# A change to a kernel

A Trainium2 kernel in raw Bass. Each change is traced through the code before it is run; then its result is given, and at the end why.

## The inputs

The reference program's inputs, by name, type and shape:

~~~text
x: float32 [64, 64, 128]
ctx_512: float32 [64, 64, 64]
itok_BxS2xS_0_7: int32 [64, 64, 64]
L0_attn_W_in: float32 [128, 256]
L0_attn_conv_x_w: float32 [128, 1, 4]
L0_attn_conv_x_b: float32 [128]
L0_attn_conv_z_w: float32 [128, 1, 4]
L0_attn_conv_z_b: float32 [128]
L0_attn_W_q: float32 [128, 96]
L0_attn_W_k: float32 [128, 96]
L0_attn_W_v: float32 [128, 192]
L0_attn_W_g: float32 [128, 192]
L0_attn_W_gk: float32 [128, 4]
L0_attn_W_b: float32 [128, 4]
L0_attn_b_b: float32 [4]
L0_attn_A_log: float32 [4]
L0_attn_dt_bias: float32 [4]
L0_attn_g_norm_w: float32 [48]
L0_attn_W_so: float32 [192, 128]
L0_attn_W_out: float32 [256, 128]
L0_xattn_ln1_g: float32 [128]
L0_xattn_ln1_b: float32 [128]
L0_xattn_ln2_g: float32 [128]
L0_xattn_ln2_b: float32 [128]
L0_xattn_a1_wq: float32 [16, 128, 32]
L0_xattn_a1_wk: float32 [16, 128, 32]
L0_xattn_a1_wv: float32 [16, 128, 32]
L0_xattn_a1_li1_w: float32 [512, 128]
L0_xattn_a1_li1_b: float32 [128]
L0_xattn_a1_lnx_g: float32 [128]
L0_xattn_a1_lnx_b: float32 [128]
L0_xattn_a1_lny_g: float32 [128]
L0_xattn_a1_lny_b: float32 [128]
L0_xattn_a1_ln3_g: float32 [128]
L0_xattn_a1_ln3_b: float32 [128]
L0_xattn_a1_li2_w: float32 [128, 512]
L0_xattn_a1_li2_b: float32 [512]
L0_xattn_a1_li3_w: float32 [512, 128]
L0_xattn_a1_li3_b: float32 [128]
L0_xattn_a2_wq: float32 [16, 128, 32]
L0_xattn_a2_wk: float32 [16, 64, 32]
L0_xattn_a2_wv: float32 [16, 64, 32]
L0_xattn_a2_li1_w: float32 [512, 128]
L0_xattn_a2_li1_b: float32 [128]
L0_xattn_a2_lnx_g: float32 [128]
L0_xattn_a2_lnx_b: float32 [128]
L0_xattn_a2_lny_g: float32 [64]
L0_xattn_a2_lny_b: float32 [64]
L0_xattn_a2_ln3_g: float32 [128]
L0_xattn_a2_ln3_b: float32 [128]
L0_xattn_a2_li2_w: float32 [128, 512]
L0_xattn_a2_li2_b: float32 [512]
L0_xattn_a2_li3_w: float32 [512, 128]
L0_xattn_a2_li3_b: float32 [128]
L0_ffn_in_proj_w: float32 [384, 128]
L0_ffn_in_proj_b: float32 [384]
L0_ffn_out_w: float32 [128, 128]
L0_ffn_out_b: float32 [128]
L0_ffn_gate_w: float32 [8, 128]
L0_ffn_gate_b: float32 [8]
L0_ffn_w1: float32 [8, 512, 128]
L0_ffn_b1: float32 [8, 512]
L0_ffn_w2: float32 [8, 128, 512]
L0_ffn_b2: float32 [8, 128]
L0_ffn_ln1_g: float32 [128]
L0_ffn_ln1_b: float32 [128]
L0_ffn_ln2_g: float32 [128]
L0_ffn_ln2_b: float32 [128]
L1_attn_w_qkv: float32 [128, 384]
L1_attn_w_out: float32 [128, 128]
L1_attn_b_out: float32 [128]
L1_xattn_proj_in: float32 [8, 256, 128]
L1_xattn_proj_out: float32 [8, 128, 256]
L1_ffn_Wg: float32 [128, 8]
L1_ffn_W1: float32 [8, 128, 512]
L1_ffn_b1: float32 [8, 512]
L1_ffn_W2: float32 [8, 512, 128]
L1_ffn_b2: float32 [8, 128]
~~~

## The kernel

This version passes the check below. Parts that the changes do not touch are left out, as marked.

~~~python
from contextlib import ExitStack
import numpy as np
import concourse.bass as bass
from concourse import mybir
F32 = mybir.dt.float32
I32 = mybir.dt.int32
ALU = mybir.AluOpType
ACT = mybir.ActivationFunctionType
AX = mybir.AxisListType.X
EPS = 1e-5
NEG = -1e30
NT = 2
W = 128 * NT
NB = 2 * NT
NG = 32 // NT
NS = 4
NP = 8 // NS
def delay(a, b):
    return 60 if a == b else 260 if b == "pe" else 200 if a == "pe" else 140
TL = 1
class Op:
    def __init__(self, eng, fn, waits, sem, ns):
        self.eng, self.fn, self.waits, self.sem, self.ns = eng, fn, waits, sem, ns
        self.used = False
        self.n = None
        self.t = None
class Queues:
    ENG = ("pe", "act", "dve", "pool", "sp")
    def __init__(self):
        self.q = {e: [] for e in self.ENG}
        self.part = {}
        self.slot = -1
    def put(self, eng, fn, *waits, sem=None, ns=150, table=None):
        flat = []
        def add(w):
            if w is None:
                return
            if isinstance(w, Op):
                w.used = True
                flat.append(w)
            else:
                for x in w:
                    add(x)
        add(waits)
        op = Op(eng, fn, flat, sem, ns)
        op.table = table
        self.part.setdefault((eng, self.slot), []).append(op)
        return op
    def merge(self):
        clock = {e: 0.0 for e in self.ENG}
        table = None
        at = {k: 0 for k in self.part}
        ready = {}
        left = sum(len(v) for v in self.part.values())
        while left:
            best = None
            for k, ops in self.part.items():
                if at[k] == len(ops):
                    continue
                if k not in ready:
                    t = 0.0
                    for w in ops[at[k]].waits:
                        if w.t is None:
                            t = None
                            break
                        t = max(t, w.t + delay(w.eng, k[0]))
                    if t is None:
                        continue
                    ready[k] = t
                start = max(clock[k[0]], ready[k])
                if best is None or (start, ready[k]) < best[0]:
                    best = ((start, ready[k]), k)
            (start, _), k = best
# ... lines 74 to 76 left out
            left -= 1
            if op.table is not None and op.table != table:
                table = op.table
                start += 1283
# ... lines 81 to 83 left out
    def number(self):
        for e in self.ENG:
            n = 0
            for op in self.q[e]:
                if op.sem is None and op.used:
                    n += 1
                    op.n = n
    def emit(self, eng, handle, sems):
        seen = {}
        for op in self.q[eng]:
            need = {}
            for w in op.waits:
                key = w.eng if w.sem is None else w.sem
                val = w.n if w.sem is None else 16
                if need.get(key, 0) < val:
                    need[key] = val
            for key, val in need.items():
                if seen.get(key, 0) < val:
                    seen[key] = val
                    handle.wait_ge(sems[key], val)
            ins = op.fn(handle)
            if op.sem is not None:
                ins.then_inc(sems[op.sem], 16)
            elif op.used:
                ins.then_inc(sems[eng], 1)
def columns(parts):
    at, out = 0, {}
    for name, n in parts:
        out[name] = (at, n)
        at += n
    return out, at
CST, CST_N = columns([
    ("ident", 128), ("le", 128), ("sl", 128), ("nm0", 128), ("nm1", 128), ("nm2", 128), ("nm3", 128), ("nn", 128),
    ("laterT", 64), ("causal", 64), ("m32", 4), ("m8", 16), ("m24", 4), ("tri", 64), ("half", 1), ("one", 1), ("eids", 8),
])
COL, COL_N = columns([
    ("cxw", 4), ("cxb", 1), ("czw", 4), ("czb", 1),
    ("a1_xg", 1), ("a1_xb", 1), ("a1_yg", 1), ("a1_yb", 1), ("a1_3g", 1), ("a1_3b", 1), ("a1_li2b", 4),
    ("a2_xg", 1), ("a2_xb", 1), ("a2_yg", 1), ("a2_yb", 1), ("a2_3g", 1), ("a2_3b", 1), ("a2_li2b", 4),
    ("ipb", 2), ("f_b1", 32), ("g_b1", 32), ("f_b2", 128), ("g_b2", 128),
])
ROW, ROW_N = columns([
    ("ln1g", 128), ("ln1b", 128), ("a1_li1b", 128), ("a1_li3b", 128), ("ln2g", 128), ("ln2b", 128),
    ("a2_li1b", 128), ("a2_li3b", 128), ("vb", 128), ("outb", 128), ("f1g", 128), ("f1b", 128), ("f2g", 128), ("f2b", 128),
    ("bout", 128), ("gnw", 48), ("dtb", 8), ("alog", 4), ("gateb", 8),
])
WA, WA_N = columns([
    ("win", 256), ("wtm", 584), ("wso", 256), ("wout", 256),
    ("a1_wq", 512), ("a1_wk", 512), ("a1_wv", 512), ("a1_li1", 512), ("a1_li2", 512), ("a1_li3", 512),
    ("a2_wq", 512), ("a2_wk", 512), ("a2_wv", 512), ("a2_li1", 512), ("a2_li2", 512), ("a2_li3", 512),
])
WS, WS_N = columns([("ip", 384), ("fo", 128), ("fg", 8), ("qkv", 384), ("lo", 128), ("wg", 8)])
WM_N = 8192
WX_N = 4096
def build(nc, x, ctx, itok, cst, col, row, wa, ws, wf, wx, wl, out):
    Q = Queues()
    put = Q.put
    es = ExitStack()
    with es:
        def sb(name, cols, dt=F32):
            return es.enter_context(nc.sbuf_tensor(name, [128, cols], dt))
        X = sb("X", 32 * 128)
# ... lines 146 to 151 left out
        EA = sb("EA", 4)
        AR_N = 35200
        AR = sb("AR", AR_N)
        PS = es.enter_context(nc.psum_tensor("PS", [128, 8, 512], F32))
        names = list(Queues.ENG)
        dma_names = []
        def c(name, a=0, b=None):
            o, n = CST[name]
            return Cs[:, o + a:o + (n if b is None else b)]
        def cl(name, j=0):
            o, n = COL[name]
            return Cl[:, o + j:o + j + 1]
        def rw(name):
            o, n = ROW[name]
            return Rw[:, o:o + n]
        def w_a(name):
            o, n = WA[name]
            return R0[:, o:o + n]
        def w_s(name):
            o, n = WS[name]
            return Wsm[:, o:o + n]
        ID = c("ident")
        def dma(dst, src, *waits):
            name = f"d{len(dma_names)}"
            dma_names.append(name)
            return put("sp", lambda e: e.dma_start(dst, src), *waits, sem=name)
        def cost(eng, o):
            n = 1
            for d in o.shape[1:]:
                n *= d
            return {"act": 100 + 0.8 * n, "dve": 70 + 1.04 * n, "pool": 60 + 2.2 * n, "pools": 100 + 4.0 * n, "pow": 180 * n}[eng]
        def mm(o, l, r, start, stop, *w):
            return put("pe", lambda e: e.matmul(o, l, r, start=start, stop=stop), *w, ns=1.75 * max(int(np.prod(r.shape[1:])), 64))
        def tr(o, i, *w):
            n = i.shape[0]
            return put("pe", lambda e: e.transpose(o, i, ID[0:n, 0:n]), *w, ns=107)
        def act(o, i, f, *w, bias=0.0, scale=1.0):
            return put("act", lambda e: e.activation(o, i, f, bias=bias, scale=scale), *w, ns=cost("act", o) + (60 if not isinstance(scale, float) else 0),
                       table=f if f in (ACT.Exp, ACT.Silu, ACT.Gelu, ACT.Ln) else None)
        def tt(eng, o, a, b, op, *w):
            return put(eng, lambda e: e.tensor_tensor(o, a, b, op), *w, ns=cost("pow" if op == ALU.pow else eng, o))
        def ts(eng, o, a, s1, s2, op0, op1, *w):
            if op1 is None:
                return put(eng, lambda e: e.tensor_scalar(o, a, s1, None, op0), *w, ns=cost("pools" if eng == "pool" else eng, o))
            return put(eng, lambda e: e.tensor_scalar(o, a, s1, s2, op0, op1), *w, ns=cost("pools" if eng == "pool" else eng, o))
        def stt(o, a, s, b, op0, op1, *w):
            return put("dve", lambda e: e.scalar_tensor_tensor(out=o, in0=a, scalar=s, in1=b, op0=op0, op1=op1), *w, ns=cost("dve", o))
        def red(o, a, op, *w):
            return put("dve", lambda e: e.tensor_reduce(o, a, AX, op), *w, ns=cost("dve", a))
        def cp(eng, o, a, *w):
            if eng == "act":
                return act(o, a, ACT.Copy, *w)
            return put(eng, lambda e: e.tensor_copy(o, a), *w, ns=cost(eng, o))
        def bc(ap, dim, n):
            return ap.unsqueeze(dim).broadcast_to(list(ap.shape[:dim]) + [n] + list(ap.shape[dim:]))
        class Slot:
            def __init__(self, i):
                self.i = i
                self.turn = 0
                self.free = [[] for _ in range(NP)]
                self.end = []
                self.base, self.size = 0, 0
                self.at = 0
            def one(self):
                b = self.turn % NP
                self.turn += 1
                return b, PS[:, NP * self.i + b, :], self.free[b]
            def two(self):
                if self.turn % 2:
                    self.turn += 1
                b = self.turn % NP
                self.turn += 2
                p = NP * self.i + b
                return b, PS[:, p:p + 2, :].rearrange("p a n -> p (a n)"), self.free[b] + self.free[b + 1]
            def read(self, b, tok, n=1):
                for j in range(n):
                    self.free[b + j] = [tok] if isinstance(tok, Op) else list(tok)
            def reset(self):
                self.at = self.base
            def buf(self, n):
                a = self.at
                self.at += n
                assert self.at <= self.base + self.size, (self.at - self.base, self.size)
                return AR[:, a:a + n]
# ... lines 236 to 247 left out
        def stats(src, n, st, mv, rs, *w):
            last = []
            for t in range(n):
                a = put("dve", lambda e, t=t: e.bn_stats(st[:, t, :], src[:, t, :]), *w)
                last.append(a)
            ag = [put("dve", lambda e, t=t: e.bn_aggr(mv[:, t, :], st[:, t, :]), last[t]) for t in range(n)]
            a = ts("dve", rs, mv[:, :, 1], EPS, None, ALU.add, None, ag)
            half = c("half").broadcast_to([128, n])
            b = tt("pool", rs, rs, half, ALU.pow, a, t_cst)
            return ag[-1], b
        def norm(dst, src, n, mv, rs, *w, eng="dve"):
            return [ts(eng, dst[:, t, :], src[:, t, :], mv[:, t, 0:1], rs[:, t:t + 1], ALU.subtract, ALU.mult, *w)
                    for t in range(n)]
        def v3(ap, a):
            return ap.rearrange("p (a b) -> p a b", a=a)
        def flip(s, src, waits, outs):
# ... lines 264 to 266 left out
            for t in range(NT):
                last = tr(ps[0:n, 128 * t:128 * t + 128], src[:, t, :], fr, waits[t] if len(waits) == NT else waits, t_cst)
            done = []
            for eng, o, sc, bi, w in outs:
                if sc is None:
                    done.append(cp(eng, o, ps[0:n, :], last, w))
                elif eng == "act":
                    done.append(act(o, ps[0:n, :], ACT.Identity, last, w, t_col, done[-1:], bias=bi, scale=sc))
                else:
                    done.append(ts(eng, o, ps[0:n, :], sc, bi, ALU.mult, ALU.add, last, w, t_col, done[-1:]))
            s.read(b, done)
            return done
        class Small:
            def __init__(self, s):
                self.st = v3(s.buf(6 * NT), NT)
                self.mv = v3(s.buf(2 * NT), NT)
                self.rs = s.buf(NT)
        def quads(s, D, project, tail, qm, kF, V, v_done, B, oT, scale, mode):
            NA = 2 * NB
            qv = qm.rearrange("p (b j s) -> p b j s", b=NB, j=4)
            P, mx, sm, PT = B["P"], B["mx"], B["sm"], B["PT"]
            P3 = P.rearrange("p (a t) -> p a t", t=64)
            def scores(tok):
                b, S, fr = s.one()
                for i in range(NB):
                    for j in range(4):
                        p, h = j // 2, 64 * (j % 2)
                        last = mm(S[h:h + 64, p * W + i * 64:p * W + i * 64 + 64], qv[:, i, j, :],
                                  kF[:, 64 * i:64 * i + 64], True, True, fr, tok)
                B["qm_free"] = [last]
                return b, S, last
            nxt = scores(project(0))
            yield
            done = []
            for g in range(4):
                b, S, last = nxt
                S3 = S.rearrange("p (a t) -> p a t", t=64)
                if mode == "causal":
                    a = tt("dve", P3, S3, bc(c("causal"), 1, NA), ALU.add, last, B["P_free"])
                    s.read(b, a)
                    m = red(mx, P3, ALU.max, a, B["mx_free"])
                    a = tt("dve", P3, P3, bc(mx, 2, 64), ALU.subtract, m)
                else:
                    m = red(mx, S3, ALU.max, last, B["mx_free"])
                    a = tt("dve", P3, S3, bc(mx, 2, 64), ALU.subtract, m, B["P_free"])
                    s.read(b, a)
                B["mx_free"] = [a]
                e = act(P, P, ACT.Exp, a, scale=scale)
                yield
                if g < 3:
                    tok = project(g + 1)
                r = red(sm, P3, ALU.add, e, B["sm_free"])
                r = put("dve", lambda e_: e_.reciprocal(sm, sm), r, ns=119)
                yield
                b, T, fr = s.one()
                for i in range(NB):
                    last = tr(T[:, 128 * i:128 * i + 128], P[:, 128 * i:128 * i + 128], fr, e)
                B["P_free"] = [last, r]
                if mode == "later":
                    t0 = tt("dve", v3(PT, NA), v3(T, NA), bc(c("laterT"), 1, NA), ALU.mult, last, B["PT_free"])
                else:
                    t0 = cp("act", PT, T, last, B["PT_free"])
                s.read(b, t0)
                yield
                b, O, fr = s.one()
                for p in range(2):
                    for i in range(NT):
                        col0 = (i * 2 + p) * 4 * D
                        last = mm(O[:, col0:col0 + 4 * D], PT[:, p * W + i * 128:p * W + i * 128 + 128],
                                  V[:, i, :, (4 * g + 2 * p) * D:(4 * g + 2 * p + 2) * D], True, True, fr, t0, v_done)
                B["PT_free"] = [last]
                if g < 3:
                    nxt = scores(tok)
                h0 = 0 if D == 32 else 4 * g
                part = []
                for be in range(2):
                    for pi in range(2):
                        i0 = O[64 * pi:64 * pi + 64, 0:8 * NT * D].rearrange(
                            "p (i a e h d) -> p i a e h d", i=NT, a=2, e=2, h=2)[:, :, :, be, pi, :]
                        o0 = oT[64 * be:64 * be + 64, :, :].rearrange(
                            "p i (h d) -> p i h d", d=D)[:, :, h0 + pi:h0 + pi + 3:2, :]
                        r0 = sm[64 * pi:64 * pi + 64, :].rearrange("p (a i e) -> p i a e", a=2, i=NT)[:, :, :, be]
                        part.append(tt("dve", o0, i0, bc(r0, 3, D), ALU.mult, last, r, B["oT_free"]))
                s.read(b, part)
                B["sm_free"] = part
                B["o_done"] = part
                done += part
                if tail is not None:
                    tail(g)
                yield
            B["o_done"] = done
        def zero_half(V, *w):
            return [put("dve", lambda h, e=e: h.memset(V[64 * e:64 * e + 64, :, 1 - e, :], 0.0), *w, ns=500) for e in range(2)]
        def attn_bufs(s):
            return {"P": s.buf(2 * W), "mx": s.buf(2 * NB), "sm": s.buf(2 * NB), "PT": s.buf(2 * W),
                    "P_free": [], "mx_free": [], "sm_free": [], "PT_free": [], "qm_free": [], "oT_free": []}
        def mha(s, pf, xin, xin_done, xb, B, U, mode, ystuff):
            sm = U["small"]
            zx, zy = U["zx"], U["zy"]
            ag, rs = stats(xin, NT, sm.st, sm.mv, sm.rs, xin_done)
            yield
            nz = norm(U["z"], xin, NT, sm.mv, sm.rs, ag, rs)
            t_xb = tt("pool", xb, xin, bc(rw(pf + "_li1b"), 1, NT), ALU.add, xin_done, t_row, U["xb_free"])
            yield
            outs = [("act", zx, cl(pf + "_xg"), cl(pf + "_xb"), U["z_free"])]
            if ystuff is None:
                outs.append(("dve", zy, cl(pf + "_yg"), cl(pf + "_yb"), U["z_free"]))
            d = flip(s, U["z"], nz, outs)
            t_zx = d[0]
            if ystuff is None:
                t_zy = d[1]
                KY = 128
            else:
                yT, t_y = ystuff
                t_zy = flip(s, yT, t_y, [("act", zy[0:64, :], cl(pf + "_yg")[0:64], cl(pf + "_yb")[0:64], U["z_free"])])[0]
                KY = 64
            yield
            V = U["V"]
            v_done = []
            for t in range(NT):
                b, ps, fr = s.one()
                m = mm(ps, zy[0:KY, 128 * t:128 * t + 128], w_a(pf + "_wv")[0:KY, :], True, True, fr, t_zy, t_wa1)
                eng = "act" if t % 2 else "dve"
                part = [cp(eng, V[64 * e:64 * e + 64, t, e, :], ps[64 * e:64 * e + 64, :], m) for e in range(2)]
                v_done += part
                s.read(b, part)
            yield
            oF_done = []
            oT = U["oT"]
            def project(g):
                b, ps, fr = s.one()
                ps = ps[:, 0:W]
                m = mm(ps, w_a(pf + "_wq")[:, 128 * g:128 * g + 128], zx, True, True, fr, t_zx, t_wa1)
                qv = U["qm"].rearrange("p (b j s) -> p b j s", b=NB, j=4)
                q_done = []
                for j in range(4):
                    i0 = ps.rearrange("p (b s) -> p b s", b=NB)
                    if g % 2:
                        q_done.append(act(qv[:, :, j, :], i0, ACT.Copy, m, B["qm_free"], scale=c("m32", j, j + 1)))
                    else:
                        q_done.append(ts("dve", qv[:, :, j, :], i0, c("m32", j, j + 1), None, ALU.mult, None, m, B["qm_free"]))
                s.read(b, q_done)
                b, ps, fr = s.one()
                ps = ps[:, 0:W]
                m = mm(ps, w_a(pf + "_wk")[0:KY, 128 * g:128 * g + 128], zy[0:KY, :], True, True, fr, t_zy)
                k_done = cp("act", U["kF"], ps, m, B["qm_free"])
                s.read(b, k_done)
                return q_done, k_done
            def tail(g):
                b, ps, fr = s.one()
                for t in range(NT):
                    m = tr(ps[:, 128 * t:128 * t + 128], oT[:, t, :], fr, B["o_done"])
                B["oT_free"] = [m]
                oF_done.append(cp("act", U["oF"][:, W * g:W * g + W], ps[:, 0:W], m))
                s.read(b, oF_done[-1])
            yield from quads(s, 32, project, tail, U["qm"], U["kF"], V, [v_done, U["vz"]], B, oT, 32 ** -0.5, mode)
            b, ps, fr = s.one()
            for t in range(NT):
                for g in range(4):
                    m = mm(ps[:, 128 * t:128 * t + 128], U["oF"][:, W * g + 128 * t:W * g + 128 * t + 128],
                           w_a(pf + "_li1")[:, 128 * g:128 * g + 128], g == 0, g == 3, fr, oF_done)
            yield
# ... lines 429 to 438 left out
            yield
            h = U["oF"]
            h_done = []
            for f in range(4):
# ... lines 443 to 455 left out
        def delta(s, G):
# ... lines 457 to 460 left out
            xF = s.buf(W)
            pad = [v3(s.buf(NB * 68), NB) for _ in range(2)]
            cv = [s.buf(W) for _ in range(2)]
            qk = v3(s.buf(NT * 288), NT)
# ... lines 465 to 470 left out
            AT = [s.buf(512) for _ in range(TL)]
            MT = [s.buf(512) for _ in range(TL)]
            XX = [s.buf(512) for _ in range(TL)]
            XT = [s.buf(512) for _ in range(TL)]
            PP = [s.buf(512) for _ in range(TL)]
            ET = [s.buf(512) for _ in range(TL)]
            UU = [s.buf(192) for _ in range(TL)]
            RR = [s.buf(192) for _ in range(TL)]
            o = v3(s.buf(NT * 192), NT)
            sq = o
            sq_o = v3(km[:, 0:192 * NT], NT)
            oF = kq
            yF = cv[0]
            xi = Xv[:, NT * G:NT * G + NT, :]
# ... lines 485 to 495 left out
            for i in range(2):
                b, ps, fr = s.one()
                ps = ps[:, 0:W]
                m = mm(ps, w_a("win")[:, 128 * i:128 * i + 128], xF, True, True, fr, t_xF, t_wa0)
                ev = cp("act", pad[i][:, :, 1:65], ps.rearrange("p (b s) -> p b s", b=NB), m)
                s.read(b, ev)
                wn, bn = ("cxw", "cxb") if i == 0 else ("czw", "czb")
                o3 = v3(cv[i], NB)
                a = ts("dve", o3, pad[i][:, :, 0:64], cl(wn, 0), cl(bn), ALU.mult, ALU.add, ev, z0, t_col)
                for j in range(1, 4):
# ... lines 506 to 574 left out
            for half in range(NT // TL):
                tl = list(range(TL * half, TL * half + TL))
                T = {}
                for i, t in enumerate(tl):
                    GR = v3(PP[i], 4)
# ... lines 580 to 609 left out
                for lv in range(1, 4):
# ... lines 611 to 621 left out
                    for i, t in enumerate(tl):
# ... lines 623 to 630 left out
                        if lv < 3:
# ... lines 632 to 634 left out
                            for h in range(4):
                                m = tr(ps[:, 128 * h:128 * h + 128], XX[i][:, 128 * h:128 * h + 128], fr, T["x", i])
                            T["xt", i] = cp("act", XT[i], ps, m)
                            s.read(b, T["xt", i])
                        else:
# ... lines 640 to 645 left out
                for it in range(4):
                    for i, t in enumerate(tl):
                        src = bv[:, t, :] if it == 0 else RR[i]
                        b, ps, fr = s.one()
                        for h in range(4):
                            m = mm(ps[:, 48 * h:48 * h + 48], XT[i][:, 128 * h:128 * h + 128], src[:, 48 * h:48 * h + 48],
                                   True, True, fr, T["r", i], T["xt", i])
                        T["u", i] = cp("act", UU[i], ps[:, 0:192], m, ufree if it == 0 else T["um", i])
                        s.read(b, T["u", i])
                        T["rm", i] = m
# ... lines 656 to 667 left out
                for i, t in enumerate(tl):
                    b, ps, fr = s.one()
                    for h in range(4):
                        m = mm(ps[:, 48 * h:48 * h + 48], MT[i][:, 128 * h:128 * h + 128], UU[i][:, 48 * h:48 * h + 48],
                               True, True, fr, T["u", i], T["mm", i])
                    o_done.append(cp("act", o[:, t, :], ps[:, 0:192], m))
                    s.read(b, o_done[-1])
                ufree = list(o_done)
                yield
            a = tt("pool", sq_o, o, o, ALU.mult, o_done, t_kb)
            a = red(v3(rn[:, 0:4 * NT], NT), sq_o.rearrange("p t (h d) -> p t h d", d=48), ALU.add, a, t_kb)
            a = ts("dve", rn[:, 0:4 * NT], rn[:, 0:4 * NT], 1.0 / 48, EPS, ALU.mult, ALU.add, a)
            a = tt("pool", rn[:, 0:4 * NT], rn[:, 0:4 * NT], c("half").broadcast_to([128, 4 * NT]), ALU.pow, a)
            yield
            o16 = o.rearrange("p t (h d) -> p (t h) d", d=48)
# ... lines 683 to 687 left out
            for t in range(NT):
                m = tr(ps[:, 128 * t:128 * t + 128], o[:, t, 0:128], fr, a)
            f0 = cp("act", oF[:, 0:W], ps[:, 0:W], m)
            s.read(b, f0)
            b, ps, fr = s.one()
            for t in range(NT):
                m = tr(ps[0:64, 128 * t:128 * t + 128], o[:, t, 128:192], fr, a)
            f1 = cp("act", oF[0:64, W:2 * W], ps[0:64, 0:W], m)
            s.read(b, f1)
            yield
            b, ps, fr = s.one()
            ps = ps[:, 0:W]
            mm(ps, w_a("wso")[:, 0:128], oF[:, 0:W], True, False, fr, f0)
            m = mm(ps, w_a("wso")[0:64, 128:256], oF[0:64, W:2 * W], False, True, f1)
            y = cp("act", yF, ps, m, e_vg, e_qk)
            s.read(b, y)
            yield
# ... lines 705 to 707 left out
                m = mm(ps[:, 128 * t:128 * t + 128], cv[1][:, 128 * t:128 * t + 128], w_a("wout")[:, 128:256], False, True, s_done)
            a = tt("dve", xi, v3(ps[:, 0:W], NT), xi, ALU.add, m)
            s.read(b, a)
            xw[G] = [a]
            s.end = [a]
            yield
        def xattn(s, G):
            s.reset()
            end = s.end
            sm = Small(s)
            sm2 = Small(s)
            x1 = v3(s.buf(W), NT)
            x3 = v3(s.buf(W), NT)
            eT = v3(s.buf(64 * NT), NT)
            U = {"small": sm, "z": v3(s.buf(W), NT), "zx": s.buf(W), "zy": s.buf(W), "V": s.buf(1024 * NT).rearrange("p (t e n) -> p t e n", t=NT, e=2),
                 "qm": s.buf(4 * W), "kF": s.buf(W), "oT": v3(s.buf(W), NT), "oF": s.buf(4 * W),
                 "xo": v3(s.buf(W), NT), "z_free": [], "xb_free": [], "xo_free": []}
            xb = v3(s.buf(W), NT)
            B = attn_bufs(s)
            vz = zero_half(U["V"], end)
            xi = Xv[:, NT * G:NT * G + NT, :]
            t_e = dma(eT, ctx[W * G:W * (G + 1), :].rearrange("(t p) d -> p t d", p=128), end)
            ag, rs = stats(xi, NT, sm.st, sm.mv, sm.rs, xw[G], end)
            r2 = s.buf(NT)
            a = tt("pool", r2, sm.rs, sm.rs, ALU.mult, rs, end)
            a = tt("pool", r2, r2, sm.mv[:, :, 1], ALU.mult, a)
            a = ts("pool", r2, r2, EPS, None, ALU.add, None, a)
            a = tt("pool", r2, r2, c("half").broadcast_to([128, NT]), ALU.pow, a)
            a = tt("pool", sm.rs, sm.rs, r2, ALU.mult, a)
            yield
            nz = norm(x1, xi, NT, sm.mv, sm.rs, ag, a)
# ... lines 739 to 742 left out
            yield
            U["vz"] = vz
            yield from mha(s, "a1", x1, a, xb, B, U, "later", None)
            b, ps, m, t_r = U["res"]
# ... lines 747 to 762 left out
        def small_attn(s, src, src_done, wqkv, qb, kb, vb, mode, waits, N):
            qF, kF, V, qm, oT, B = N["qF"], N["kF"], N["V"], N["qm"], N["oT"], N["B"]
            b, ps, fr = s.one()
            ps = ps[:, 0:W]
            m = mm(ps, wqkv[:, 0:128], src, True, True, fr, src_done, waits)
            if qb is None:
                tq = cp("act", qF, ps, m)
            else:
                tq = act(qF, ps, ACT.Identity, m, bias=qb)
            s.read(b, tq)
            b, ps, fr = s.one()
            ps = ps[:, 0:W]
            m = mm(ps, wqkv[:, 128:256], src, True, True, fr, src_done)
            if kb is None:
                tk = cp("dve", kF, ps, m)
            else:
                tk = ts("dve", kF, ps, kb, None, ALU.add, None, m)
            s.read(b, tk)
            yield
            b, ps, fr = s.one()
            for t in range(NT):
                m = mm(ps[:, 128 * t:128 * t + 128], src[:, 128 * t:128 * t + 128], wqkv[:, 256:384], True, True, fr)
            tv = []
            for e in range(2):
                r = slice(64 * e, 64 * e + 64)
                if vb is None:
                    tv.append(cp("act", V[r, :, e, :], v3(ps[r, 0:W], NT), m))
                else:
                    tv.append(tt("dve", V[r, :, e, :], v3(ps[r, 0:W], NT), bc(vb[r], 1, NT), ALU.add, m))
            s.read(b, tv)
            tv = tv + N["vz"]
            yield
            def project(g):
                qv = qm.rearrange("p (b j s) -> p b j s", b=NB, j=4)
                qd = []
                for j in range(4):
                    i0 = qF.rearrange("p (b s) -> p b s", b=NB)
                    mk = c("m8", 4 * g + j, 4 * g + j + 1)
                    if j < 3:
                        qd.append(act(qv[:, :, j, :], i0, ACT.Copy, tq, B["qm_free"], scale=mk))
                    else:
                        qd.append(ts("dve", qv[:, :, j, :], i0, mk, None, ALU.mult, None, tq, B["qm_free"]))
                return qd, tk
            yield from quads(s, 8, project, None, qm, kF, V, tv, B, oT, N["scale"], mode)
            done = B["o_done"]
            b, ps, fr = s.one()
            for t in range(NT):
                m = tr(ps[:, 128 * t:128 * t + 128], oT[:, t, :], fr, done)
            N["o"] = (b, ps, m)
            yield
        def small_bufs(s, scale):
            V = s.buf(2 * W).rearrange("p (t e n) -> p t e n", t=NT, e=2)
            return {"qF": s.buf(W), "kF": s.buf(W), "V": V, "vz": zero_half(V, s.end), "qm": s.buf(4 * W), "oT": v3(s.buf(W), NT),
                    "B": attn_bufs(s), "scale": scale}
        def gates(s, lg, gt, waits, cmp, aux, n):
            c4 = cmp.rearrange("p (t e f) -> p t e f", t=n, e=8)
            tri = c("tri").rearrange("p (e f) -> p e f", e=8)
            rk = v3(aux[:, 0:8 * n], n)
            mx, sm = aux[:, 8 * n:9 * n], aux[:, 9 * n:10 * n]
            last = []
            for t in range(n):
                lf = bc(lg[:, t, :], 1, 8)
                le_ = bc(lg[:, t, :], 2, 8)
                a = tt("dve", c4[:, t], lf, le_, ALU.is_equal, waits)
                a = tt("dve", c4[:, t], c4[:, t], tri, ALU.mult, a)
                b = tt("dve", cmp2(s)[:, t], lf, le_, ALU.is_gt, waits)
                last.append(tt("dve", c4[:, t], c4[:, t], cmp2(s)[:, t], ALU.add, a, b))
            a = red(rk, c4, ALU.add, last)
            a = ts("dve", rk, rk, 1.5, None, ALU.is_lt, None, a)
            m = red(mx, lg, ALU.max, waits)
            b = tt("dve", gt, lg, bc(mx, 2, 8), ALU.subtract, m)
            e = act(gt, gt, ACT.Exp, b)
            e = tt("dve", gt, gt, rk, ALU.mult, e, a)
            r = red(sm, gt, ALU.add, e)
            r = put("dve", lambda h: h.reciprocal(sm, sm), r)
            return tt("dve", gt, gt, bc(sm, 2, 8), ALU.mult, r)
        def cmp2(s):
            return s.cmp2
        def experts(s, tF, t_done, gt, g_done, WE, t_w, b1, b2, acc, acc_done, hb, gT, nf, end):
            nh = len(hb)
            w1 = WE[0].rearrange("p (e f) -> p e f", e=8)
            w2 = WE[1].rearrange("p (e f d) -> p e f d", e=8, f=nf)
            if b2 is not None:
                b, ps, fr = s.one()
                for t in range(NT):
                    m = tr(ps[0:8, 128 * t:128 * t + 128], gt[:, t, :], fr, g_done)
                a = cp("act", gT[0:8, :], ps[0:8, 0:W], m, end)
                s.read(b, a)
                b, ps, fr = s.one()
# ... lines 852 to 859 left out
            def second(e, hd):
                h = hb[e % nh]
                b, ps, fr = s.one()
                for t in range(NT):
                    for f in range(nf):
                        m = mm(ps[:, 128 * t:128 * t + 128], h[:, W * f + 128 * t:W * f + 128 * t + 128],
                               w2[:, e, f, :], f == 0, f == nf - 1, fr, hd)
                hfree[e % nh] = [m]
                for t in range(NT):
                    acc_t[t] = stt(acc[:, t, :], ps[:, 128 * t:128 * t + 128], gt[:, t, e:e + 1], acc[:, t, :],
                                   ALU.mult, ALU.add, m, g_done, acc_t[t])
                s.read(b, list(acc_t))
            for e in range(8):
                hd = []
                for f in range(nf):
# ... lines 875 to 877 left out
                    o = hb[e % nh][:, W * f:W * f + W]
                    bi = b1[:, nf * e + f:nf * e + f + 1] if b1 is not None else 0.0
                    if f % 4 == 3:
                        a = ts("dve", o, ps, bi, 0.0, ALU.add, ALU.max, m, hfree[e % nh])
                    else:
                        a = act(o, ps, ACT.Relu, m, hfree[e % nh], bias=bi)
                    s.read(b, a)
                    hd.append(a)
                    if f % 2:
                        yield
                if pend is not None:
                    second(*pend)
                    yield
# ... lines 891 to 895 left out
        def sweep(gen, size, base):
            for i, s in enumerate(slots):
                s.base, s.size = base + i * size, size
                Q.slot = i
                mine = list(range(i, NG, NS))
                if i % 2 and len(gen) > 1:
                    order = [(gen[0], mine[0])]
                    for a, b in zip(mine, mine[1:]):
# ... lines 904 to 911 left out
        def join():
            both = [t for s in slots for t in s.end]
            for s in slots:
                s.end = list(both)
            return both
        sweep([delta, xattn], AR_N // NS, 0)
        ph1 = join()
        WM = AR[:, 0:8192]
        WX = AR[:, 8192:12288]
        CF = AR[:, 12288:16384]
        SF = WX
# ... lines 923 to 948 left out
        def across(s, G):
            s.reset()
            N = small_bufs(s, 8 ** -0.5)
# ... lines 952 to 964 left out
        def moe_bufs(s):
            s.cmp2 = s.buf(64 * NT).rearrange("p (t e f) -> p t e f", t=NT, e=8)
            return {"small": Small(s), "z": v3(s.buf(W), NT), "x": v3(s.buf(W), NT), "xF": s.buf(W),
                    "cmp": s.buf(64 * NT), "aux": s.buf(10 * NT), "lg": v3(s.buf(8 * NT), NT), "gt": v3(s.buf(8 * NT), NT),
                    "h": [s.buf(4 * W) for _ in range(2)], "gT": s.buf(W)}
        def ffn0(s, G):
            s.reset()
            U = moe_bufs(s)
# ... lines 973 to 1013 left out
        def attn1(s, G):
# ... lines 1015 to 1017 left out
            N = small_bufs(s, 128 ** -0.5)
# ... lines 1019 to 1038 left out
        def xattn1(s, G):
            s.reset()
            U = moe_bufs(s)
# ... lines 1042 to 1055 left out
            for e in range(8):
                a = stt(pr, iti, float(e), cx, ALU.is_equal, ALU.mult, t_c, t_i, prf)
                a = red(U["gt"][:, :, e], pr, ALU.add, a)
                prf = [a]
                gd.append(a)
# ... lines 1061 to 1066 left out
        def ffn1(s, G):
            s.reset()
            U = moe_bufs(s)
# ... lines 1070 to 1078 left out
            for t in range(NT):
                m = mm(ps[:, 8 * t:8 * t + 8], U["xF"][:, 128 * t:128 * t + 128], w_s("wg"), True, True, fr, t_F)
            l = cp("dve", U["lg"], v3(ps[:, 0:8 * NT], NT), m)
            s.read(b, l)
            gd = gates(s, U["lg"], U["gt"], [l], U["cmp"], U["aux"], NT)
# ... lines 1084 to 1096 left out
        sems = {n: es.enter_context(nc.semaphore("s_" + n)) for n in names + dma_names}
# ... lines 1098 to 1101 left out
        def _(e):
            Q.emit("pe", e, sems)
        @block.vector
        def _(e):
            Q.emit("dve", e, sems)
        @block.scalar
        def _(e):
            Q.emit("act", e, sems)
        @block.gpsimd
        def _(e):
            Q.emit("pool", e, sems)
        @block.sync
        def _(e):
            Q.emit("sp", e, sems)
            for st in stores:
                e.wait_ge(sems[st.sem], 16)
ctxk_holder = [None]
def constants():
    p = np.arange(128)
    r, q = p[:, None], p[None, :]
    same = (r // 64) == (q // 64)
    parts = {"ident": r == q, "le": same & (r <= q), "sl": same & (q < r)}
    for lv in range(4):
        n = 2 ** lv
        parts[f"nm{lv}"] = -1.0 * (((r // (2 * n)) == (q // (2 * n))) & ((q // n) % 2 == 1) & ((r // n) % 2 == 0))
    parts["nn"] = -1.0 * (same & (r // 16 < q // 16))
    t = np.arange(64)[None, :]
    parts["laterT"] = (r % 64) > t
    parts["causal"] = NEG * (t > (r % 64))
    parts["m32"] = (r // 32) == np.arange(4)[None, :]
    parts["m8"] = (r // 8) == np.arange(16)[None, :]
    parts["m24"] = (r // 24) == np.arange(4)[None, :]
    e = np.arange(8)
    parts["tri"] = np.broadcast_to((e[None, :] < e[:, None]).reshape(1, 64), (128, 64))
    parts["half"] = np.full((128, 1), -0.5)
    parts["one"] = np.full((128, 1), 1.0)
    parts["eids"] = np.broadcast_to(e[None, :], (128, 8))
    return np.concatenate([np.asarray(parts[n], np.float32).reshape(128, -1) for n in CST], axis=1)
def kernel(**inputs):
    import numpy as _np
    import concourse.bacc as _bacc
    from concourse import mybir as _mybir
    from concourse.bass_utils import run_bass_kernel_spmd as _run
    I = {k: _np.asarray(v) for k, v in inputs.items() if hasattr(v, "shape")}
    def rows(a, n=128):
        a = a.reshape(a.shape[0], -1)
        if a.shape[0] == n:
            return a
        return _np.concatenate([a, _np.zeros((n - a.shape[0], a.shape[1]), a.dtype)], axis=0)
    def split(a, n):
        return a.reshape(n, 128, -1).transpose(1, 0, 2).reshape(128, -1)
    A, Xn, Fn = "L0_attn_", "L0_xattn_", "L0_ffn_"
    wa = {"win": I[A + "W_in"],
          "wtm": _np.concatenate([I[A + n] for n in ("W_v", "W_g", "W_gk", "W_b", "W_q", "W_k")], axis=1),
          "wso": _np.concatenate([I[A + "W_so"][:128], rows(I[A + "W_so"][128:])], axis=1),
          "wout": split(I[A + "W_out"], 2)}
    col = {"cxw": I[A + "conv_x_w"][:, 0, :], "cxb": I[A + "conv_x_b"][:, None],
           "czw": I[A + "conv_z_w"][:, 0, :], "czb": I[A + "conv_z_b"][:, None]}
    for pf in ("a1", "a2"):
        k = Xn + pf + "_"
        for n in ("wq", "wk", "wv"):
            wa[pf + "_" + n] = rows(I[k + n].transpose(1, 0, 2).reshape(I[k + n].shape[1], 512))
        wa[pf + "_li1"] = split(I[k + "li1_w"], 4)
        wa[pf + "_li2"] = I[k + "li2_w"]
        wa[pf + "_li3"] = split(I[k + "li3_w"], 4)
        for n, m in (("xg", "lnx_g"), ("xb", "lnx_b"), ("yg", "lny_g"), ("yb", "lny_b"), ("3g", "ln3_g"), ("3b", "ln3_b")):
            col[pf + "_" + n] = rows(I[k + m][:, None])
        col[pf + "_li2b"] = I[k + "li2_b"].reshape(4, 128).T
    col["ipb"] = I[Fn + "in_proj_b"][:256].reshape(2, 128).T
    col["f_b1"] = I[Fn + "b1"].reshape(32, 128).T
    col["g_b1"] = I["L1_ffn_b1"].reshape(32, 128).T
    col["f_b2"] = rows(I[Fn + "b2"])
    col["g_b2"] = rows(I["L1_ffn_b2"])
    row = {"ln1g": Xn + "ln1_g", "ln1b": Xn + "ln1_b", "a1_li1b": Xn + "a1_li1_b", "a1_li3b": Xn + "a1_li3_b",
           "ln2g": Xn + "ln2_g", "ln2b": Xn + "ln2_b", "a2_li1b": Xn + "a2_li1_b", "a2_li3b": Xn + "a2_li3_b",
           "outb": Fn + "out_b", "f1g": Fn + "ln1_g", "f1b": Fn + "ln1_b", "f2g": Fn + "ln2_g", "f2b": Fn + "ln2_b",
           "bout": "L1_attn_b_out", "gnw": A + "g_norm_w", "alog": A + "A_log", "gateb": Fn + "gate_b"}
    row = {k: I[v] for k, v in row.items()}
# ... lines 1180 to 1188 left out
    v2 = I["L1_ffn_W2"].reshape(8, 4, 128, 128).transpose(2, 0, 1, 3).reshape(128, -1)
    def pack(parts, order):
        return _np.ascontiguousarray(_np.concatenate([parts[n] for n in order], axis=1))
    arrays = {
        "x": I["x"].reshape(4096, 128),
# ... lines 1194 to 1205 left out
    for name, a in arrays.items():
        a = _np.ascontiguousarray(a)
        feeds[f"in_{name}"] = a
        ap[name] = nc.dram_tensor(f"in_{name}", a.shape, _mybir.dt.from_np(a.dtype), kind="ExternalInput").ap()
    out = nc.dram_tensor("out_0", (4096, 128), _mybir.dt.float32, kind="ExternalOutput").ap()
# ... lines 1211 to 1216 left out
~~~

## The check

Each version is built for the chip and then run in the instruction-level simulator with its race detector on. The run must end, and the outputs must be finite and agree with the reference within bounds. A version can fail by a data race, a semaphore race, a deadlock, NaN or inf, wrong values, a read of memory that it has not written, or a refusal by the build. The simulator fills memory that was never written with NaN and refuses most reads of bytes that still belong to an earlier tile. The race detector takes semaphore waits and drains, with what follows from them, as order. Queue order serves between TensorE's matmuls and transposes, except in the row-tile case below; on another engine it does not order a compute instruction's write after an earlier compute instruction's read, whatever the distance. It also counts as data races, when nothing orders them, two engines on one PSUM bank and 32-partition quadrant, reads included; two matmuls from different row tiles of one tiling mode into one bank and quadrant; and two Pool instructions in which different Q7 cores both read or both write the same 16 partitions, the cores being counted from each operand's start partition. A wait on an engine's compute instruction covers its earlier compute instructions. Most reads of SBUF or PSUM bytes last written under another tensor's name are refused, padding included.

## Change 1, to the kernel above

~~~diff
--- before.py
+++ after.py
@@ -283,7 +283,7 @@
                 self.rs = s.buf(NT)
         def quads(s, D, project, tail, qm, kF, V, v_done, B, oT, scale, mode):
             NA = 2 * NB
-            qv = qm.rearrange("p (b j s) -> p b j s", b=NB, j=4)
+            qv = None if D == 32 else qm.rearrange("p (b j s) -> p b j s", b=NB, j=4)
             P, mx, sm, PT = B["P"], B["mx"], B["sm"], B["PT"]
             P3 = P.rearrange("p (a t) -> p a t", t=64)
             def scores(tok):
@@ -291,8 +291,11 @@
                 for i in range(NB):
                     for j in range(4):
                         p, h = j // 2, 64 * (j % 2)
-                        last = mm(S[h:h + 64, p * W + i * 64:p * W + i * 64 + 64], qv[:, i, j, :],
-                                  kF[:, 64 * i:64 * i + 64], True, True, fr, tok)
+                        if D == 32:
+                            lq, rk = qm[32 * j:32 * j + 32, 64 * i:64 * i + 64], kF[32 * j:32 * j + 32, 64 * i:64 * i + 64]
+                        else:
+                            lq, rk = qv[:, i, j, :], kF[:, 64 * i:64 * i + 64]
+                        last = mm(S[h:h + 64, p * W + i * 64:p * W + i * 64 + 64], lq, rk, True, True, fr, tok)
                 B["qm_free"] = [last]
                 return b, S, last
             nxt = scores(project(0))
@@ -397,14 +400,7 @@
                 b, ps, fr = s.one()
                 ps = ps[:, 0:W]
                 m = mm(ps, w_a(pf + "_wq")[:, 128 * g:128 * g + 128], zx, True, True, fr, t_zx, t_wa1)
-                qv = U["qm"].rearrange("p (b j s) -> p b j s", b=NB, j=4)
-                q_done = []
-                for j in range(4):
-                    i0 = ps.rearrange("p (b s) -> p b s", b=NB)
-                    if g % 2:
-                        q_done.append(act(qv[:, :, j, :], i0, ACT.Copy, m, B["qm_free"], scale=c("m32", j, j + 1)))
-                    else:
-                        q_done.append(ts("dve", qv[:, :, j, :], i0, c("m32", j, j + 1), None, ALU.mult, None, m, B["qm_free"]))
+                q_done = [cp("dve" if g % 2 == 0 else "act", U["qm"], ps, m, B["qm_free"])]
                 s.read(b, q_done)
                 b, ps, fr = s.one()
                 ps = ps[:, 0:W]
@@ -720,7 +716,7 @@
             x3 = v3(s.buf(W), NT)
             eT = v3(s.buf(64 * NT), NT)
             U = {"small": sm, "z": v3(s.buf(W), NT), "zx": s.buf(W), "zy": s.buf(W), "V": s.buf(1024 * NT).rearrange("p (t e n) -> p t e n", t=NT, e=2),
-                 "qm": s.buf(4 * W), "kF": s.buf(W), "oT": v3(s.buf(W), NT), "oF": s.buf(4 * W),
+                 "qm": s.buf(W), "kF": s.buf(W), "oT": v3(s.buf(W), NT), "oF": s.buf(4 * W),
                  "xo": v3(s.buf(W), NT), "z_free": [], "xb_free": [], "xo_free": []}
             xb = v3(s.buf(W), NT)
             B = attn_bufs(s)
~~~

### Trace

1. The diff, hunk by hunk.
 - Hunk 1: `qv` in `quads` becomes `None` when `D == 32`. A Python view only.
 - Hunk 2: the score matmuls for `D == 32` take `qm[32*j:32*j+32, 64*i:64*i+64]` and the same slice of `kF`, so K falls from 128 to 32. The output slice of PSUM bank `S` is unchanged.
 - Hunk 3: `project` in `mha` replaces four masked writes of `qm` with one `cp`, on dve for even `g` and on act for odd `g`.
 - Hunk 4: `U["qm"]` in `xattn` shrinks from `4 * W` = 1024 to `W` = 256 columns.

2. Hunk 1. Could `None` be indexed? The only printed use of `qv` in `quads` is in `scores`, and it now sits under `else`. `mha` calls `quads(s, 32, ...)`, and `small_attn` calls it with 8. With 8, `qm` is still `s.buf(4 * W)` from `small_bufs`, so the four-way rearrange still fits. Closed by `lq, rk = qv[:, i, j, :], ...` under `else`.

3. Hunk 3, values. Before, block j of `qm` held the projection times `m32` column j. `parts["m32"]` is `(r // 32) == np.arange(4)`, so it kept partitions 32j to 32j+31 and zeroed the rest. Contracting over 128 partitions with the others zero equals contracting over the 32 kept ones. The `ps` columns are in order (b s), so block i is columns 64i to 64i+63, and the new slice `64 * i:64 * i + 64` picks that block. For i=3 it is 192:256, inside W=256. `kF` is copied whole from `ps[:, 0:W]` with the same partition layout. The scores are mathematically the same.

4. Hunk 3, order. `q_done` is a list of one op, and `put` flattens lists, so `return q_done, k_done` still makes the score matmuls wait for both copies. `s.read(b, q_done)` stores a list of one op as the bank's free condition. The copy reads PSUM after `m` and writes `qm` after `B["qm_free"]`, which is `[last]`, the final score matmul of the previous g. For g=0 that list is empty on first use. Does waiting on `last` cover the other fifteen matmuls, now that they use several row groups? The Trainium skill's TensorE page states that matmuls start and end in program order even when packed, so a single increment on the last one suffices. Closed.

5. The removed act and ts forms waited on `m` and `qm_free`; the new `cp` carries both. The masks came from `c("m32", ...)`, and no data from them is needed now. For dve, `tensor_copy` PSUM to SBUF in fp32 is legal; for act, `ACT.Copy` needs no table in this model.

6. Hunk 4. Every printed reader of `U["qm"]` is in `mha`: the `cp` writes [128, 256], and `quads` reads columns up to 256. The slot's total falls by 768 columns, so the assertion in `buf` cannot become tighter. Parts of mha and xattn are left out, so another use of `qm` there cannot be checked. All bytes lie in the tensor `AR`, so a shifted offset changes no tensor name. The `cp` writes all of `qm` before its first read.

7. Hunk 2, operands. lhsT is 32 partitions by 64 columns and rhs is 32 by 64; both begin at partition 32j, that is 0, 32, 64, 96. The output is 64 partitions by 64 columns at h = 0 or 64. Do the start partitions suit the array? The TensorE page says the tile position follows the operands' start partitions, with row and column at 0/32/64/96. Row starts 0, 32, 64, 96 are in that set, and column starts 0 and 64 are too. On the printed evidence the form is legal; how the builder treats a start at 96 is not printed, so a small chance of refusal stays.

8. Hunk 2, PSUM. Run the first trip, i=0, with NB=4 and W=256:
 - j=0: p=0, h=0; `S[0:64, 0:64]`, row tile at 0.
 - j=1: p=0, h=64; `S[64:128, 0:64]`, row tile at 32.
 - j=2: p=1, h=0; `S[0:64, 256:320]`, row tile at 64.
 - j=3: p=1, h=64; `S[64:128, 256:320]`, row tile at 96.
 Middle trip, i=2: columns 128:192 for j=0 and 1, and 384:448 for j=2 and 3. Last trip, i=3: 192:256 and 448:512.
 All sixteen outputs lie in the one bank returned by `s.one()`, which is 512 fp32 columns wide.

9. Can two of these meet in one bank and quadrant from different row tiles? j=0 and j=2 both write quadrants 0 and 1 of bank `S`, from rows 0-31 and 64-95. Their shapes are identical, K=32 and M=64, so the tiling mode is the same. j=1 and j=3 do the same in quadrants 2 and 3, from rows 32-63 and 96-127. The columns are disjoint, but the PSUM page says that collisions go by bank and quadrant, not by address, and that different row tiles may not access the same bank at the same time.

10. Does anything order j=0 before j=2? The call is `mm(..., lq, rk, True, True, fr, tok)`. The waits are `fr`, the earlier readers of the bank, and `tok`, the two projection copies. Neither names an earlier score matmul. `emit` also drops a wait already met through `seen`, so none of the sixteen waits on PE itself. Only queue order is left. Is that enough, given in-order completion in step 4? Matmuls from different row tiles run concurrently with starts about 4 ns apart, so their writes overlap although their ends are in order. The check excepts row tiles from queue order and counts exactly this pair as a race.

11. Was the earlier form exposed? There every score matmul spanned 128 rows, so there was a single row tile and queue order served. Splitting by `32 * j` is what creates the row tiles. The accumulate flags are not the trouble: with `start=True` on each and no accumulation, clearing the bank's bits loses nothing, so overwriting is correct on paper.

12. Could other work fall between the pair and order it? `merge` may place another slot's PE op between, but that adds no wait between j=0 and j=2. Eight pairs of i-trips and both halves repeat the pattern in every g, slot and group. The remaining `P`, `O` and transpose code is untouched and waits on `last` as before.

13. Weighing. Values, buffer sizes, waits and initialisation hold. The fault is the pair j=0 / j=2 (and j=1 / j=3), with different row tiles in one bank and quadrant and no semaphore between them, present on the first score block of `xattn`. The forecast is a data race reported by the detector. A build refusal over the operand at partition 96 would come earlier, but the printed rules allow it.

Verdict before the run: it fails with a data race (chance of passing: 6 in 100).

### Result

The version failed with a data race.

~~~text
PsumBankConflict: PSUM bank conflict (core 0): PE WRITE(PS) and the earlier PE WRITE(PS) both use PSUM bank 0, partitions 0-31, and nothing orders them: the earlier instruction is PE instruction #723 and engine PE is only synchronized with PE instructions through #722. PSUM collision: two Tensor Engine matmuls from different row tiles (stationary operands at SBUF partitions 0 and 64, tiling mode 32x64) write the same PSUM bank quadrant (partitions 0-63 and 0-63) without ordering. The PE array runs different row tiles of one tiling mode concurrently; on trn2 this is NRT error 1004 (PSUM_COLLISION) at 4 or more fp32 columns per matmul and silently wrong sums at 1-2 columns.
Prior Instruction I-999 :  PE Matmult wait:S[s_act]>=180 out=[dt.float32@PS_set:[[4096, 64], [1, 64]]] in=[dt.float32@AR_set+3748:[[35200, 32], [1, 64]], dt.float32@AR_set+3492:[[35200, 32], [1, 64]]] start_tensor_calc=True stop_tensor_calc=True tile_size=(32, 64) tile_position=(0, 0) 
Current Instruction I-1001 :  PE Matmult out=[dt.float32@PS_set+256:[[4096, 64], [1, 64]]] in=[dt.float32@AR_set+2256548:[[35200, 32], [1, 64]], dt.float32@AR_set+2256292:[[35200, 32], [1, 64]]] start_tensor_calc=True stop_tensor_calc=True tile_size=(32, 64) tile_position=(64, 0) 
~~~

## Trying a fix

Steps 8 to 10 found it. The message's pair is j=0 (rows 0, `S[0:64, 0:64]`, bank 0) and j=2 (rows 64, column 256), two queue places later. A repair must supply a semaphore wait between the `p` halves; splitting the loop by `p` needs only one.

~~~diff
--- before.py
+++ after.py
@@ -289,12 +289,14 @@
             def scores(tok):
                 b, S, fr = s.one()
-                for i in range(NB):
-                    for j in range(4):
-                        p, h = j // 2, 64 * (j % 2)
-                        if D == 32:
-                            lq, rk = qm[32 * j:32 * j + 32, 64 * i:64 * i + 64], kF[32 * j:32 * j + 32, 64 * i:64 * i + 64]
-                        else:
-                            lq, rk = qv[:, i, j, :], kF[:, 64 * i:64 * i + 64]
-                        last = mm(S[h:h + 64, p * W + i * 64:p * W + i * 64 + 64], lq, rk, True, True, fr, tok)
+                for p in range(2):
+                    prev = last if p and D == 32 else None
+                    for i in range(NB):
+                        for j in (2 * p, 2 * p + 1):
+                            h = 64 * (j % 2)
+                            if D == 32:
+                                lq, rk = qm[32 * j:32 * j + 32, 64 * i:64 * i + 64], kF[32 * j:32 * j + 32, 64 * i:64 * i + 64]
+                            else:
+                                lq, rk = qv[:, i, j, :], kF[:, 64 * i:64 * i + 64]
+                            last = mm(S[h:h + 64, p * W + i * 64:p * W + i * 64 + 64], lq, rk, True, True, fr, tok, prev)
                 B["qm_free"] = [last]
                 return b, S, last
~~~

All eight matmuls of `p` = 0 precede those of `p` = 1, and `prev` is their last, so one PE wait covers them. Within a half, j selects separate quadrants, so each bank quadrant sees one row tile. The next use of the bank waits on its reader. The wait points backward, so it cannot deadlock. PE gains one counted increment per score block, and `merge` may interleave the slots differently; a latent ordering fault could then show, which seems unlikely. Chance of passing: 88 in 100.

The patched version passed the check.

The pass confirms that the one PE wait between the `p` halves closes the race; the patched version was not run on a chip. It cures the fault and keeps the K=32 slices and the smaller `qm`. It gives up overlap between the halves, including j=0 with j=3 and j=1 with j=2, which share no quadrant. With `D == 8`, `prev` stays `None`, so no increment is added and only the matmul order changes there. The word "must" was too strong for the wait: a separate PSUM bank for each `p` half would also keep the conflicting row tiles apart.

## Why change 1 failed

The rule that decides the case is in the check and on the PSUM page: different row tiles of one tiling mode may not write one bank and quadrant unordered, whatever the columns. Before the change every score matmul spanned 128 rows, a single row tile, so queue order served. The hazard is real on a chip: each matmul writes 64 fp32 columns, and the Trainium skill's PSUM page gives error 1004 from 4 columns up.

The trace in hindsight. The forecast of the trace was right, and steps 8 to 10 decided it. Step 12 miscounts with "Eight pairs of i-trips": `NB` is 4, so there are four i-trips with two conflicting pairs each (j=0/2 and j=1/3), eight pairs within trips per call of `scores`, besides the pairs across trips. The doubt of step 7 is settled: the build accepted the start at partition 96, and the patched version, which keeps those slices, passed. Step 6 left open a use of `qm` in the omitted lines of mha and xattn; the patched version keeps the smaller buffer and the run showed no trouble from it.

To carry over. When full-height matmuls are split by row slices of their operands, list each output's bank and 32-partition quadrant against its row tile. Matmuls from two row tiles of one tiling mode that write one bank and quadrant need an ordering wait or an explicit drain between them, or else separate banks or quadrants, even with disjoint columns.
